# A change to a kernel

A Trainium2 kernel in Tile. Each change is traced through the code before it is run; then its result is given, and at the end why.

## The inputs

The reference program's inputs, by name, type and shape:

~~~text
x: float32 [8, 256, 56, 56]
L0_conv_w_reduce: float32 [64, 256]
L0_conv_b_reduce: float32 [64]
L0_conv_w_span: float32 [784, 64]
L0_conv_b_span: float32 [784]
L1_conv_w1: float32 [256, 256, 3, 3]
L1_conv_w2: float32 [256, 256, 3, 3]
L1_conv_g1: float32 [256]
L1_conv_b1: float32 [256]
L1_conv_g2: float32 [256]
L1_conv_b2: float32 [256]
~~~

## The kernel

This version passes the check below. Parts that the changes do not touch are left out, as marked.

~~~python
from contextlib import ExitStack
from itertools import chain
import concourse.bass as bass
import concourse.tile as tile
from concourse import mybir, bass_isa
from concourse._compat import with_exitstack
F32 = mybir.dt.float32
F32R = mybir.dt.float32r
AF = mybir.ActivationFunctionType
ALU = mybir.AluOpType
AX = mybir.AxisListType
PSUM = bass.MemoryType.PSUM
DRAM = bass.MemoryType.DRAM
SBUF = bass.MemoryType.SB
P = 128
B, C, H, W = 8, 256, 56, 56
HW = H * W
CT = C // P
K, PAD, G = 7, 3, 16
KK = K * K
CR = C // 4
GN_EPS = 1e-5
BN_EPS = 1e-5
CH = P // 2
NCQ = C // CH
GQ = G // NCQ
GP = GQ // 2
HH = H // 2
NHW = HH * W
PY, PX = 3, 8
TY, TX = 10, W // PX
NP = PY * PX
NT = 2 * (TY - 1) * TX
NE = 2 * TX
QY, QX = PY + K - 1, PX + K - 1
NQ = QY * QX
LEAD = (PY - 1) * QX + PX - 1
WL = LEAD + NQ
HQ = TY * PY + K - 1
UNITS = ((0, 3, 0), (3, 3, 0), (6, 2, 0), (8, 4, 3), (12, 4, 2), (16, 4, 3), (20, 4, 2))
NU = GP * len(UNITS)
A_COLS = (NT * NP + NE * PX) * GQ
PER_ROW = (2, 2, 2, 1, 2, 2, 1, 2, 2, 0)
NQB = 5
PLEAD = 2
ENDS = (0, TY - 2, TY - 1)
RIM_AT = 1
NCB = 4
NC = NHW // NCB
WT = 6
HT = H // 4 // 2
HR = 4 * HT
NH = HR * W
NM = HT * W
RAW = HR + 1
WP = W + 2
SCALE = 6.0
ORDER = (1, 2, 3, 4, 0, 5)
QN, QJ = 48, 3 * C // 48
QS = WT
SLOT = (0, 2, 3, 4, 5, 1)
QM, QM2 = 6, 12
@with_exitstack
def involution_tri_block_kernel(
    ctx: ExitStack, tc: tile.TileContext,
    x, x_nb, w_red, b_red, w_line, b_tile, w_all, b_all, w1, w2, g1, b1, g2, b2, grp, ident, half, rims, out,
):
    nc = tc.nc
    out = out.rearrange("b c h w -> b c (h w)")
    const = ctx.enter_context(tc.tile_pool(name="const", bufs=1))
    small = ctx.enter_context(tc.tile_pool(name="small", bufs=2))
    dram = ctx.enter_context(tc.tile_pool(name="dram", bufs=1, space=DRAM))
    def scratch(name):
        return [[dram.tile([P, HW], F32, tag=f"{name}_{b}_{t}", name=f"{name}_{b}_{t}")
                 for t in range(CT)] for b in range(B)]
    x1_d, y1_d, y2_d = scratch("x1d"), scratch("y1d"), scratch("y2d")
    wq_d = [dram.tile([P, QS * CT * 3 * C], F32, tag=f"wqd{i}", name=f"wqd{i}") for i in range(2)]
    def const_tile(shape, name):
        return const.tile(shape, F32, tag=name, name=name)
    def loaded(shape, name, src):
        t_ = const_tile(shape, name)
        nc.scalar.dma_start(t_, src)
        return t_
    grp_sb = loaded([P, P], "grp_sb", grp)
    g1_sb, b1_sb, g2_sb, b2_sb = (
        loaded([P, CT], name + "_sb", src)
        for name, src in (("g1", g1), ("b1", b1), ("g2", g2), ("b2", b2)))
    st1, st2 = (const_tile([P, CT, 2, 2 * B + 1], name) for name in ("st1", "st2"))
    nc1, nc2 = (const_tile([P, CT], name) for name in ("nc1", "nc2"))
# ... lines 90 to 92 left out
    def rstd_of(var, eps, name):
        n = var.shape[1]
        ve = small.tile([P, n], F32, tag=f"rs_ve{n}", name=f"ve_{name}")
        nc.vector.tensor_scalar(ve, var, eps, None, ALU.add)
        sq = small.tile([P, n], F32, tag=f"rs_sq{n}", name=f"sq_{name}")
        nc.scalar.activation(sq, ve, AF.Sqrt)
        r0 = small.tile([P, n], F32, tag=f"rs_r0{n}", name=f"r0_{name}")
        nc.vector.reciprocal(r0, sq)
        e = small.tile([P, n], F32, tag=f"rs_e{n}", name=f"e_{name}")
# ... lines 102 to 104 left out
        r = small.tile([P, n], F32, tag=f"rs_r{n}", name=f"r_{name}")
        nc.vector.tensor_tensor(r, r0, e, ALU.mult)
        return r
    def image_stats(st, xt, j):
        nc.vector.bn_stats(st[:, j, :], xt[:, j * NC:(j + 1) * NC])
    def group_norm_params(mv, dst, psum_tile, name, means=None):
        n = mv.shape[1]
        ps = psum_tile(f"gnp_{name}")
# ... lines 113 to 115 left out
        gm = small.tile([P, n, 2], F32, tag=f"gn_gm{n}", name=f"gm_{name}")
# ... lines 117 to 119 left out
        d = small.tile([P, n], F32, tag=f"gn_d{n}", name=f"d_{name}")
# ... lines 121 to 126 left out
        var = small.tile([P, n], F32, tag=f"gn_var{n}", name=f"var_{name}")
# ... lines 128 to 131 left out
    def batch_norm_params(stats, shift, gamma, beta, name):
        mv = small.tile([P, CT, 2], F32, tag="bn_mv", name=f"bmv_{name}")
        nc.vector.tensor_reduce(mv, stats, AX.X, ALU.add)
        nc.vector.tensor_scalar(mv, mv, 1.0 / (B * HW), None, ALU.mult)
        d = small.tile([P, CT], F32, tag="bn_d", name=f"bd_{name}")
# ... lines 137 to 146 left out
    def piece_of(pool, name):
        return pool.tile([P, (4 + QS) * QN], F32, tag="piece", bufs=2, name=f"piece_{name}")
    def paced(events):
        for r in range(max(events) + 1):
            for f in events.get(r, ()):
                f()
            yield
# ... lines 154 to 156 left out
        def col(n=1):
            n_cols[0] += n
            return cols[:, n_cols[0] - n:n_cols[0]]
# ... lines 160 to 162 left out
        held = {}
        def fetch(j):
            held[j] = piece_of(pool, name)[:, :f]
            nc.sync.dma_start(held[j], w_dram[:, j * f:(j + 1) * f])
        def seek(j):
            v = w[:, j * f:(j + 1) * f] if w is not None else held[j]
            nc.vector.tensor_reduce(mx[:, j:j + 1], v, AX.X, ALU.max)
            nc.vector.tensor_reduce(mn[:, j:j + 1], v, AX.X, ALU.min)
            if w is not None:
                nc.scalar.activation(v, v, AF.Identity, accum_out=s[:, j:j + 1])
        def add(j):
            nc.vector.tensor_reduce(s[:, j:j + 1], held.pop(j), AX.X, ALU.add)
# ... lines 175 to 184 left out
        sums, ends = col(), col(2)
# ... lines 186 to 194 left out
        ps = psum_tile(f"ends_{name}")
        nc.tensor.matmul(ps[:, P:P + 1], v[:, :P], sums, start=True, stop=True)
        nc.tensor.transpose(ps[:2, :P], ends, transposer)
        mean, top = cols[:, 0:1], mx[:, 0:1]
# ... lines 199 to 204 left out
        ps = psum_tile(f"all_{name}")
# ... lines 206 to 222 left out
        held = {}
        def part(x, k):
            return x[:, k * QN:(k + 1) * QN]
        def fetch(k):
            v = held[k] = piece_of(pool, name)
            nc.sync.dma_start(v[:, :3 * QN], w_dram[:, k * 3 * QN:(k + 1) * 3 * QN])
        def ternary(k):
            w, u = held[k][:, :3 * QN], held[k][:, 3 * QN:]
            g = u[:, :3 * QN]
            nc.vector.tensor_scalar(g, w, mean, hi, ALU.subtract, ALU.is_gt)
            nc.vector.tensor_scalar(w, w, mean, lo, ALU.subtract, ALU.is_lt)
            nc.vector.tensor_tensor(g, g, w, ALU.subtract)
            j = k % QJ
            c0, c1 = max(C, j * QN) - j * QN, min(2 * C, (j + 1) * QN) - j * QN
            if c0 < c1:
                g1 = part(u, 0)[:, c0:c1]
                nc.vector.tensor_scalar(g1, g1, 2.0, None, ALU.mult)
            nc.vector.tensor_tensor(part(w, 0), part(u, 1), part(u, 2), ALU.add)
        def planes_of(k):
            w, u = held[k][:, :3 * QN], held[k][:, 3 * QN:]
            e, f = part(w, 0), part(w, 1)
            g1, g0, g2 = (part(u, k) for k in range(3))
            nc.vector.scalar_tensor_tensor(f, g2, 4.0, g0, ALU.mult, ALU.add)
            nc.vector.tensor_tensor(part(u, 3), e, g1, ALU.add)
            nc.vector.tensor_tensor(part(u, 4), e, g1, ALU.subtract)
            nc.vector.scalar_tensor_tensor(part(u, 5), g1, 2.0, f, ALU.mult, ALU.add)
            nc.vector.scalar_tensor_tensor(part(u, 6), g1, -2.0, f, ALU.mult, ALU.add)
        def store(k):
            o = k // QJ * 3 * C + k % QJ * QN
            nc.sync.dma_start(
                bass.AP(dst[:].tensor, dst[:].offset + o,
                        [[QS * CT * 3 * C, P], [CT * 3 * C, QS], [1, QN]]),
                held.pop(k)[:, 4 * QN:])
# ... lines 256 to 261 left out
    def weights(i, k):
        w = (wqb if k in ORDER[4:] else wqa).tile([P, CT, 3, C], F32R, tag=f"wq{k}",
                                                  name=f"wq{i}_{k}")
        n = CT * 3 * C
        nc.sync.dma_start(w.rearrange("p t k o -> p (t k o)").bitcast(F32),
                          wq_d[i - 1][:, SLOT[k] * n:(SLOT[k] + 1) * n])
        return w
    def load(i, n, src_d):
        b, h = n // 2, n % 2
        raws = []
        for t in range(CT):
            raw = rawp.tile([P, RAW * W], F32, tag=f"raw{t}", name=f"raw{i}_{n}_{t}")
            r0 = h * (H - RAW)
            nc.sync.dma_start(raw, src_d[b][t][:, r0 * W:(r0 + RAW) * W])
            raws.append(raw)
        return raws
    def conv_phase(i, begun, src_d, norm, stats, shift, dst_d, follow):
        wq, raws = begun
        def temp(name, tag, bufs):
            return tmpp.tile([P, CT, HT * WP], F32, tag=tag, bufs=bufs, name=name)
        def transform(n, raws, out):
# ... lines 283 to 293 left out
            def d(k):
                return xp[:, k % 4, :, k // 4:k // 4 + HT, :].rearrange("p t r w -> p t (r w)")
            def lin(dst, x, c, y):
                nc.vector.scalar_tensor_tensor(dst, x, c, y, ALU.mult, ALU.add)
            def keep(k, r):
                hi, lo = (planes.tile([P, CT, HT * WP], F32R, tag=f"pl{j}",
                                      name=f"pl{i}_{n}_{k}_{j}") for j in range(2))
                nc.scalar.copy(hi, r)
                nc.vector.tensor_tensor(lo, r, hi.bitcast(F32), ALU.subtract)
                out[k] = [v.rearrange("p t (r w) -> p t r w", w=WP) for v in (hi, lo)]
            def tmp(name):
                return temp(f"{name}{i}_{n}", "ta", 4)
            def res(k):
                return temp(f"r{k}{i}_{n}", "tr", 4)
# ... lines 308 to 341 left out
        def statistics(n, y):
            if n == 0:
                mv = small.tile([P, CT, 2], F32, tag="sh_mv", name=f"sh_mv{i}")
                for to in range(CT):
                    st = small.tile([P, 6], F32, tag=f"sh_st{to}", name=f"sh_st{i}_{to}")
                    nc.vector.bn_stats(st, y[:, to, :NM])
                    nc.vector.bn_aggr(mv[:, to, :], st)
                nc.vector.tensor_scalar(shift, mv[:, :, 0], -1.0, None, ALU.mult)
            yield from sums(n, [y[:, to] for to in range(CT)])
        def sums(n, ys):
            for to, v in enumerate(ys):
                for j, f in enumerate((AF.Identity, AF.Square)):
                    dummy = wk.tile([P, NH], F32, tag="dummy", name=f"dummy{i}_{n}_{to}_{j}")
                    if len(v.shape) > 2:
                        dst = dummy[:, :v.shape[1] * v.shape[2]].rearrange(
                            "p (r w) -> p r w", w=v.shape[2])
                    else:
                        dst = dummy
                    nc.scalar.activation(dst, v, f, bias=shift[:, to:to + 1],
                                         accum_out=stats[:, to, j, n:n + 1])
                    yield
        def last_rows(n, y, k0, m):
            for _ in sums(n, [y[:, to].rearrange("p (r k) -> p r k", k=4 * W)
                              [:, :, k0 * W:(k0 + m) * W] for to in range(CT)]):
                pass
        def row_stats(st, y, k, j):
            for to in range(CT):
                v = y[:, to].rearrange("p (r k) -> p r k", k=4 * W)[:, :, k * W:(k + 1) * W]
                nc.vector.bn_stats(st[:, to, j], v)
        def row_sums(n, st):
            mv = st[:, :, 2, :2]
            for to in range(CT):
                nc.vector.bn_aggr(mv[:, to, :], st[:, to, :2].rearrange("p n s -> p (n s)"))
            sq = st[:, :, 2, 2]
            nc.vector.tensor_tensor(mv[:, :, 0], mv[:, :, 0], shift, ALU.add)
            nc.vector.tensor_tensor(sq, mv[:, :, 0], mv[:, :, 0], ALU.mult)
            nc.vector.tensor_tensor(mv[:, :, 1], mv[:, :, 1], sq, ALU.add)
            nc.vector.tensor_scalar(stats[:, :, :, n], mv, 2.0 * HT * W, None, ALU.mult)
        done = iter(())
        nxt, begun = {}, ({}, None)
        for _ in transform(0, raws, nxt):
# ... lines 383 to 387 left out
        for n in range(2 * B):
# ... lines 389 to 398 left out
            y = wk.tile([P, CT, NH], F32, tag="y", bufs=2, name=f"y{i}_{n}")
            yr = [y.rearrange("p o (r k w) -> p o k r w", k=4, w=W)[:, :, k] for k in range(4)]
            def row_of(k, x, c, z, op):
                for to in range(CT):
                    nc.vector.scalar_tensor_tensor(yr[k][:, to], x[:, to], c, z[:, to],
                                                   ALU.mult, op)
            def half(name):
                return wk.tile([P, CT, HT, W], F32, tag=name, name=f"{name}{i}_{n}")
            m = {}
            for k in ORDER:
                ps = ps_c.tile([P, CT, 512], F32, tag="conv", name=f"c{i}_{n}_{k}")
                for to in range(CT):
                    c, last = 0, CT * 3 * 2 - 1
                    for part in cur[k]:
                        for t in range(CT):
                            for dx in range(3):
# ... lines 415 to 417 left out
                                c += 1
                if final and follow:
                    begun[0][k] = weights(i + 1, k)
                m[k] = ps[:, :, :NM].rearrange("p o (r w) -> p o r w", w=W)
                next(done, None)
                if k in (2, 4):
                    e = half("e")
                    nc.scalar.copy(e, m[k])
                if k == 2:
                    s, d = half("s"), half("d")
# ... lines 428 to 455 left out
            for to in range(CT):
                (nc.scalar if final else nc.sync).dma_start(
                    dst_d[b][to][:, h * NH:(h + 1) * NH], y[:, to])
            done = statistics(n, y)
        return begun
    with ExitStack() as ph1:
        ps_p = ph1.enter_context(tc.tile_pool(name="ps_p", bufs=3, space=PSUM))
        ps_a = ph1.enter_context(tc.tile_pool(name="ps_a", bufs=2, space=PSUM))
        def ps_tile(name):
            return ps_p.tile([P, 2, 512], F32, tag="ps", name=name)
        def ps_one(name):
            return ps_a.tile([P, 512], F32, tag="pa", name=name)
        def ps_flat(name):
            return ps_tile(name).rearrange("p a f -> p (a f)")
        apool = ph1.enter_context(tc.tile_pool(name="apool", bufs=1))
        early = ph1.enter_context(tc.tile_pool(name="early", bufs=1))
        fix = ph1.enter_context(tc.tile_pool(name="fix", bufs=1))
        xpool = ph1.enter_context(tc.tile_pool(name="xpool", bufs=2 * NCQ - 1, side="right"))
        work = ph1.enter_context(tc.tile_pool(name="work", bufs=2))
        apool1 = ph1.enter_context(tc.tile_pool(name="apool1", bufs=1))
        def load_x(b, c, j):
            if j == 0:
                xs[b, c] = xpool.tile([P, NHW], F32, tag="x", name=f"x_{b}_{c}")
            part = slice(j * NHW // 2, (j + 1) * NHW // 2)
            nc.sync.dma_start(xs[b, c][:, part], x[b, c, :, part])
        def gn1_stats(b, c, j):
            if j == 0:
                gst1[c] = small.tile([P, NCB, 6], F32, tag="gn_st", name=f"st_{b}_{c}")
                if c == 0:
                    mvs[b] = small.tile([P, NCQ, 2], F32, tag="gn_mv", name=f"mv_{b}")
            image_stats(gst1[c], xs[b, c], j)
            if j == NCB - 1:
                nc.vector.bn_aggr(mvs[b][:, c, :], gst1[c].rearrange("p n s -> p (n s)"))
        def params(b):
            dst = small.tile([P, NCQ, 2], F32, tag="gn1", name=f"gn1_{b}")
            means = []
            yield from group_norm_params(mvs.pop(b), dst, ps_one, f"a{b}", means)
            for c in range(NCQ):
                nc.vector.tensor_scalar(
                    wrn[:, c, :].rearrange("p (i r) -> p i r", i=2),
                    wr[:, c, :].unsqueeze(1).to_broadcast([P, 2, CR]),
                    dst[:, c, 0:1], None, ALU.mult)
            scale2 = small.tile([P, NCQ, 2], F32, tag="gn1s", name=f"gn1s_{b}")
            for j in range(2):
                nc.vector.tensor_scalar(scale2[:, :, j], dst[:, :, 0], half_sb[:, j:j + 1], None,
                                        ALU.mult)
            shift = small.tile([P, NCQ], F32, tag="gn1b", name=f"gn1b_{b}")
            nc.vector.tensor_tensor(shift, dst[:, :, 1], bsum, ALU.mult)
            dg = work.tile([P, 2 * PX * (TY - 1) * TX], F32, tag="add", bufs=1,
                           name=f"dg_{b}")[:, :NCQ * P].rearrange("p (c f) -> p c f", c=NCQ)
            for c in range(NCQ):
                nc.gpsimd.tensor_scalar(dg[:, c], ident_sb, means[0][:, c, 0:1], None, ALU.mult)
            yield
            yield
            ps = ps_one(f"br_{b}")
            for c in range(NCQ):
                for i in range(2):
                    nc.tensor.matmul(ps[i * CR:(i + 1) * CR, :1], wr[:CH, c, :], dst[:CH, c, 1:2],
                                     start=(c == 0), stop=(c == NCQ - 1))
            yield
            nc.vector.tensor_tensor(brn, br, ps[:, :1], ALU.add)
            ps = ps_one(f"rim_{b}")
            nc.tensor.matmul(ps[:NQ, :NCQ * P], ones[:, :NQ], dg.rearrange("p c f -> p (c f)"),
                             start=True, stop=True)
            rim = small.tile([P, NCQ, P], F32, tag="rim", bufs=1, name=f"rim_{b}")
            nc.scalar.copy(rim[:NQ].rearrange("p c f -> p (c f)"), ps[:NQ, :NCQ * P])
            prm[b] = dst, scale2, shift, rim
        def gn2_params(b0, b1):
            yield from group_norm_params(
                mv2[:, b0:b1].rearrange("p b t s -> p (b t) s"),
                gn2h[:, b0:b1].rearrange("p b t s -> p (b t) s"), ps_one, f"gn2_{b0}")
            for h in range(2):
                rows = slice(h * CH, (h + 1) * CH)
                nc.vector.tensor_copy(gn2[rows, b0:b1], gn2h[rows, b0:b1, h::2, :])
        gst1, mvs = {}, {}
        prm, xs = {}, {}
        for c in range(NCQ):
            for j in range(2):
                load_x(0, c, j)
        def fixed(shape, name, src=None, pool=fix):
            t_ = pool.tile(shape, F32, tag=name, name=name)
            if src is not None:
                nc.scalar.dma_start(t_, src)
            return t_
        kr = [fixed([P, PX, NT + (NE if py == 0 else 0)], f"kr{py}", pool=early)
              for py in range(PY)]
        wl = fixed([P, NCQ, GP, WL], "wl", pool=early)
        bt = fixed([NQ, NCQ, GQ, NP], "bt", pool=early)
        wsum, wsx = fixed([P, G], "wsum"), fixed([P, NCQ, CH], "wsx")
        rims_sb = fixed([P, 11], "rims_sb", rims)
        bsum, ones = fixed([P, NCQ], "bsum"), fixed([P, P], "ones")
        wr, wrn = fixed([P, NCQ, CR], "wr"), fixed([P, NCQ, 2 * CR], "wrn")
        ident_sb = fixed([P, P], "ident_sb", ident)
        half_sb = fixed([P, 2], "half_sb", half)
        br, brn = fixed([P, 1], "br"), fixed([P, 1], "brn")
        for j in range(2):
            nc.scalar.dma_start(br[j * CR:(j + 1) * CR, :], b_red)
            nc.scalar.dma_start(wr[j * CH:(j + 1) * CH], w_red.rearrange("(t p) o -> p t o", p=CH))
        nc.scalar.dma_start(wl, w_line)
        nc.scalar.dma_start(bt, b_tile)
        nc.gpsimd.memset(ones, 1.0)
        nf = CT * 9 * C
        wf = apool1.tile([P, A_COLS], F32, tag="a1", name="wf")
        for j in range(2):
            o = j * nf // 2
            nc.sync.dma_start(wf[:, o:o + nf // 2], w1[:, o:o + nf // 2])
        def reduce(b, py):
            n = len(range(py, HH, PY))
            for i0 in range(0, n, TY // 2):
                m = min(TY // 2, n - i0)
                ps = ps_tile(f"pk_{b}_{py}_{i0}")
                r0 = i0 * PY + py
                for c in range(NCQ):
                    for h in range(2):
                        rows = slice(h * CH, (h + 1) * CH)
                        src = xs[b, c].rearrange("p (r w) -> p r w", w=W)
                        nc.tensor.matmul(ps[:, h, :m * W], wrn[rows, c, :],
                                         src[rows, r0:r0 + (m - 1) * PY + 1:PY, :],
                                         start=(c == 0), stop=(c == NCQ - 1))
                src = ps[:, :, :m * W].rearrange("p h (k x) -> p h x k", x=PX)
                whole = min(m, TY - 1 - i0)
                nc.scalar.activation(
                    kr[py][:, :, :NT].rearrange("p x (h k) -> p h x k", h=2)
                    [:, :, :, i0 * TX:(i0 + whole) * TX],
                    src[:, :, :, :whole * TX], AF.Identity, bias=brn)
                if whole < m:
                    nc.scalar.activation(
                        kr[py][:, :, NT:].rearrange("p x (h k) -> p h x k", h=2),
                        src[:, :, :, whole * TX:], AF.Identity, bias=brn)
        def load_q(b, c, ty):
            q = qpool.tile([P, TX, P], F32, tag="q", name=f"q_{b}_{c}_{ty}")
            nc.sync.dma_start(q[:NQ].rearrange("p k c -> p (k c)"),
                              x_nb[b, c, PY * ty * QX:PY * ty * QX + NQ, :])
            return q
        def rim_of(b, c):
            sides = work.tile([P, 2, P], F32, tag="sides", name=f"sides_{b}_{c}")
            ends = work.tile([P, 9, CH], F32, tag="ends", name=f"ends_{b}_{c}")
            rim = prm[b][3][:, c]
            for dst, k0, k1, f0, f1 in ((sides, 0, 2, 0, P), (ends[:, :3], 2, 5, 0, CH),
                                        (ends[:, 3:], 5, 11, CH, P)):
                shape = [NQ, k1 - k0, f1 - f0]
                nc.gpsimd.tensor_tensor(dst[:NQ], rims_sb[:NQ, k0:k1].unsqueeze(2).to_broadcast(shape),
                                        rim[:NQ, f0:f1].unsqueeze(1).to_broadcast(shape), ALU.mult)
            around[b, c] = sides, ends
        def fill_rim(b, c, ty):
            v = loads[b, c, ty][:NQ, ::TX - 1]
            nc.gpsimd.tensor_tensor(v, v, around[b, c][0][:NQ], ALU.add)
        def views(a):
            n = NT * GQ * NP
            return (a[:NQ, :n].rearrange("q (t f) -> q t f", t=NT),
                    a[:NQ, n:].rearrange("q (t f) -> q t f", t=NE))
        def constant(b, c):
            n = (TY - 1) * TX
            xv = xs[b, c][:, :(TY - 1) * PY * W].rearrange("p (t y w) -> p y t w", y=PY, w=W)
            scale, bias = prm[b][0][:, c, 1:2], prm[b][2][:, c:c + 1]
            for i0 in (0, 2):
                ps = ps_tile(f"ks_{b}_{c}_{i0}")
                add = work.tile([P, 2 * PX * n], F32, tag="add", bufs=1, name=f"add_{b}_{c}_{i0}")
                for i in range(2):
                    py = (i0 + i) % PY
                    k0, m = (0, n) if i0 + i < PY else (NT, TX)
                    rows = slice(i * CR, (i + 1) * CR)
                    for h in range(2):
                        nc.tensor.matmul(ps[h * CH:(h + 1) * CH, i, :PX * m], wsx[rows, c, :],
                                         kr[py][rows, :, k0 + h * m:k0 + (h + 1) * m],
                                         start=True, stop=True)
                for i in range(2):
                    py = i0 + i
                    m = n if py < PY else TX
                    v = add[:, i * PX * n:i * PX * n + PX * m].rearrange(
                        "p (t w) -> p t w", w=W)
                    nc.scalar.activation(
                        v.rearrange("p t (k x) -> p t k x", x=PX),
                        ps[:, i, :PX * m].rearrange("p (x t k) -> p t k x", x=PX, k=TX),
                        AF.Identity, bias=bias, scale=scale)
                    x_ = xv[:, py] if py < PY else xs[b, c][:, PY * (TY - 1) * W:].rearrange(
                        "p (t w) -> p t w", w=W)
                    nc.gpsimd.tensor_tensor(x_, x_, v, ALU.add)
                yield
        def generate(b, c, a):
            yield from constant(b, c)
            whole, rest = (v.rearrange("q t (g p) -> q g p t", g=GQ) for v in views(a))
            for u in range(NU):
                gp, (p0, n, na) = u // len(UNITS), UNITS[u % len(UNITS)]
                ps = ps_tile(f"pg_{b}_{c}_{u}")
                nt = NT + (NE if p0 < PX else 0)
                nv, g0 = n - na, 2 * gp
                order = list(range(nv, n)) + list(range(nv))
                for j in order:
                    py, px = (p0 + j) // PX, (p0 + j) % PX
                    o = LEAD - py * QX - px
                    for i in range(2):
                        rows = slice(i * CR, (i + 1) * CR)
                        if j < nv:
                            dst = ps[:NQ, i, j:nv * nt:nv]
                        else:
                            dst = ps[:NQ, i, j * nt:(j + 1) * nt]
                        nc.tensor.matmul(dst, wl[rows, c, gp, o:o + NQ], kr[py][rows, px, :],
                                         start=True, stop=True)
                for j in range(nv, n):
                    for i in range(2):
                        nc.scalar.activation(
                            whole[:, g0 + i, p0 + j], ps[:NQ, i, j * nt:(j + 1) * nt],
                            AF.Identity, bias=bt[:, c, g0 + i, p0 + j:p0 + j + 1])
                for dst, t0, t1 in ((whole, 0, NT), (rest, NT, nt)):
                    if t0 < t1:
                        nc.vector.tensor_tensor(
                            dst[:, g0:g0 + 2, p0:p0 + nv].rearrange("q g p t -> q g t p"),
                            ps[:NQ, :, t0 * nv:t1 * nv].rearrange("q i (t p) -> q i t p", p=nv),
                            bt[:, c, g0:g0 + 2, p0:p0 + nv].unsqueeze(2).to_broadcast(
                                [NQ, 2, t1 - t0, nv]),
                            ALU.add)
                if c == NCQ - 1 and b + 1 < B and gp == GP - 1 and p0 + n in (PX, 2 * PX, NP):
                    reduce(b + 1, (p0 + n) // PX - 1)
                yield
        def apply_row(b, c, a, ty):
            ps = ps_a.tile([P, 512], F32, tag="pa", name=f"pa_{b}_{c}_{ty}")
            q = loads.pop((b, c, ty))
            whole, rest = views(a)
            if ty < TY - 1:
                av, n, t0, t1 = whole, NP, ty * TX, (TY - 1 + ty) * TX
            else:
                av, n, t0, t1 = rest, PX, 0, TX
            for k in range(TX):
                for h, t in enumerate((t0, t1)):
                    for g in range(GP):
                        o = h * CH + g * 32
                        dst = ps[o:o + 32, k * 2 * n:(k + 1) * 2 * n]
                        src = av[:, t + k, g * 2 * n:(g + 1) * 2 * n]
                        at_end = h == (ty > 0) and ty in ENDS
                        nc.tensor.matmul(dst, q[:NQ, k, o:o + 32], src,
                                         start=True, stop=not at_end)
                        if at_end:
                            v = ENDS.index(ty) * 3 + (k > 0) + (k == TX - 1)
                            nc.tensor.matmul(dst, around[b, c][1][:NQ, v, g * 32:(g + 1) * 32], src,
                                             start=False, stop=True)
            return ps, n
        def pick_out(b, c, ty, ps, n):
            even, odd = (ps[:, :TX * 2 * n].rearrange("c (k h p) -> c k h p", k=TX, h=2)
                         [:, :, h] for h in range(2))
            inv = work.tile([P, TX, NP], F32, tag="inv", bufs=3, name=f"inv_{b}_{c}_{ty}")
            iv = inv[:, :, :n]
            scale = prm[b][1][:, c]
            nc.scalar.activation(iv, even, AF.Copy, scale=scale[:, 0:1])
            nc.vector.scalar_tensor_tensor(iv, odd, scale[:, 1:2], iv, ALU.mult, ALU.add)
            y, m = ty * PY, n // PX
            xv = xs[b, c][:, y * W:(y + m) * W].rearrange("p (y t x) -> p y t x", t=TX, x=PX)
            nc.gpsimd.tensor_tensor(
                xv, xv, iv.rearrange("p t (y x) -> p y t x", x=PX), ALU.add)
        queue = [(b, c, ty) for b in range(B) for c in range(NCQ) for ty in range(TY)]
        loads, bare, around = {}, [], {}
        def prefetch():
            if queue:
                k = queue.pop(0)
                loads[k] = load_q(*k)
                bare.append(k)
        def surround(keep=PLEAD):
            while len(bare) > keep or bare and not queue:
                fill_rim(*bare.pop(0))
        def store_x1(b, c, h):
            nc.sync.dma_start(
                x1_d[b][c // 2][c % 2 * CH:(c % 2 + 1) * CH, h * NHW:(h + 1) * NHW],
                xs[b, c][h * CH:(h + 1) * CH])
        gst = {}
        def gn2_stats(b, c, ty):
            if ty == 1:
                gst[b, c] = (small.tile([P, NCB, 6], F32, tag="gn_st2", name=f"st2_{b}_{c}"), 0)
            st, j = gst[b, c]
            while j < NCB and ((j + 1) * NC <= ty * PY * W or ty == TY):
                image_stats(st, xs[b, c], j)
                j += 1
            gst[b, c] = (st, j)
            if ty == TY:
                nc.vector.bn_aggr(mv2[:, b, c, :], st.rearrange("p n s -> p (n s)"))
        newest = {}
        def pin(start=False):
            here = nc.cur_bb.bb.instructions
            fresh = []
            for i in reversed(here):
                if newest.get("all") is i:
                    break
                fresh.append(i)
            newest["all"] = here[-1]
            for i in reversed(fresh):
                if i.engine in newest and not start:
                    tc.add_manual_dep(
                        i, newest[i.engine].name,
                        mybir.DependencyInfo(mybir.DependencyClass.NoSync,
                                             mybir.DependencyReason.DATA),
                        reason="order of the text")
                newest[i.engine] = i
        for c in range(NCQ):
            for j in range(NCB):
                gn1_stats(0, c, j)
        def matrices(m):
            return (apool if m % 2 == 0 else apool1).tile(
                [P, A_COLS], F32, tag=f"a{m % 2}", name=f"a_{m}")
        held = []
        qpool = ph1.enter_context(tc.tile_pool(name="qpool", bufs=NQB))
        pieces = ph1.enter_context(tc.tile_pool(name="pieces", bufs=1))
        for _ in range(2):
            held.append(qpool.tile([P, TX, P], F32, tag="q", name=f"sums{len(held)}"))
# ... lines 758 to 761 left out
        for dst, v in ((wsum, wv), (bsum, bv)):
# ... lines 763 to 766 left out
        for _ in params(0):
            pass
        a_next = matrices(0)
        thresholds = [pieces.tile([P, n], F32, tag=f"cols{n}", name=f"cols{n}") for n in (24, 42)]
# ... lines 771 to 773 left out
        for py in range(PY):
# ... lines 775 to 778 left out
        for _ in range(NQB):
            prefetch()
        surround(PLEAD)
        for u, _ in enumerate(generate(0, 0, a_next)):
            next(found, None)
            pin()
        for _ in found:
            pass
        quarters = [(b, c) for b in range(B) for c in range(NCQ)]
        X_AT = (0, 1, 4, 5, 7, 8, 14, 15)
        PARAMS_AT = 20
        QUANT_AT = 8
# ... lines 791 to 834 left out
        for _ in quant:
# ... lines 836 to 839 left out
        for _ in gn2_params(B - 1, B):
            pass
    with ExitStack() as ph2:
        rawp, wqa, wqb, pad, tmpp, planes, wk, ps_c = (
            ph2.enter_context(tc.tile_pool(name=name, bufs=bufs, space=space))
            for name, bufs, space in (
                ("rawp", 1, SBUF), ("wqa", 1, SBUF), ("wqb", 1, SBUF), ("pad", 1, SBUF),
                ("tmpp", 1, SBUF),
                ("planes", 8, SBUF), ("wk", 1, SBUF), ("ps_c", 4, PSUM)))
        def norm_x1(dst, src, b, t, engine):
            bias, scale = gn2[:, b, t, 1:2], gn2[:, b, t, 0:1]
            if engine is nc.scalar:
                nc.scalar.activation(dst, src, AF.Identity, bias=bias, scale=scale)
            else:
                nc.vector.tensor_scalar(dst, src, scale, bias, ALU.mult, ALU.add)
        rawp.tile([P, 16], F32, tag="space", name="space")
        begun = load(1, 0, x1_d)
        begun = {k: weights(1, k) for k in ORDER[:3]}, begun
        xp = pad.tile([P, 4, CT, HT + 1, WP], F32, tag="xp", name="xp")
        nc.gpsimd.memset(xp, 0.0)
        begun = conv_phase(1, begun, x1_d, norm_x1, st1, nc1, y1_d, True)
        sc1, bi1 = batch_norm_params(st1, nc1, g1_sb, b1_sb, "bn1")
        def norm_y1(dst, src, b, t, engine):
            bias, scale = bi1[:, t:t + 1], sc1[:, t:t + 1]
            if engine is nc.scalar:
                nc.scalar.activation(dst, src, AF.Relu, bias=bias, scale=scale)
            else:
                nc.vector.tensor_scalar(dst, src, scale, bias, ALU.mult, ALU.add)
                nc.vector.tensor_scalar(dst, dst, 0.0, None, ALU.max)
        conv_phase(2, begun, y1_d, norm_y1, st2, nc2, y2_d, False)
    sc2, bi2 = batch_norm_params(st2, nc2, g2_sb, b2_sb, "bn2")
    with ExitStack() as ph4:
        fa, fb, fc, fd = (ph4.enter_context(tc.tile_pool(name=name, bufs=1))
                          for name in ("fa", "fb", "fc", "fd"))
        homes = {"y1": (fd, fa), "y2": (fd, fb), "x1": (fd, fb, fc)}
        def home(name, j):
            k = j % len(homes[name])
            return homes[name][k].tile([P, HW], F32, tag=f"{name}{k}", name=f"{name}f_{j}")
        for j in range(B * CT):
# ... lines 879 to 882 left out
            for cols in (slice(k * f, (k + 1) * f) for k in range(n)):
                y1, y2, x1 = y1f[:, cols], y2f[:, cols], x1f[:, cols]
                for v, src in ((y1, y1_d), (y2, y2_d), (x1, x1_d)):
                    nc.sync.dma_start(v, src[b][t][:, cols])
                nc.scalar.activation(y1, y1, AF.Relu, bias=bi1[:, t:t + 1], scale=sc1[:, t:t + 1])
                nc.vector.scalar_tensor_tensor(y1, y2, sc2[:, t:t + 1], y1, ALU.mult, ALU.add)
                nc.scalar.activation(y1, y1, AF.Relu, bias=bi2[:, t:t + 1])
                nc.vector.tensor_tensor(x1, x1, y1, ALU.add)
                nc.scalar.dma_start(out[b, t * P:(t + 1) * P, cols], x1)
def kernel(x, L0_conv_w_reduce, L0_conv_b_reduce, L0_conv_w_span, L0_conv_b_span,
           L1_conv_w1, L1_conv_w2, L1_conv_g1, L1_conv_b1, L1_conv_g2, L1_conv_b2):
    import numpy as np
    import concourse.bacc as bacc
    from concourse.bass_utils import run_bass_kernel_spmd
    def per_channel(v):
        return np.ascontiguousarray(np.asarray(v).reshape(CT, P).T)
    def conv_weight(w):
        v = np.asarray(w).reshape(C, CT, P, 3, 3).transpose(2, 1, 3, 4, 0)
        return np.ascontiguousarray(
            v.reshape(P, CT, 3, QJ, QN)[:, :, [1, 0, 2]].transpose(0, 1, 3, 2, 4).reshape(P, -1))
    def by_quarter(v):
        return np.ascontiguousarray(v.reshape(B, NCQ, CH, 2, -1).transpose(0, 1, 3, 2, 4)
                                    .reshape(B, NCQ, P, -1))
    xh = np.asarray(x)
    xp = np.zeros((B, C, HQ + HH, TX * PX + K - 1), np.float32)
    xp[:, :, PAD:PAD + H, PAD:PAD + W] = xh
    s = xp.strides
    r_, x_ = np.arange(P) // QX, np.arange(P) % QX
    left, right = x_ < PAD, x_ >= QX - PAD
    top, low, low2 = r_ < PAD, r_ >= PAD + HH - PY * (TY - 2), r_ >= PAD + HH - PY * (TY - 1)
    near = np.lib.stride_tricks.as_strided(
        xp, (B, NCQ, HQ, QX, TX, 2, CH),
        (s[0], CH * s[1], s[2], s[3], PX * s[3], HH * s[2], s[1]))
    ws = np.asarray(L0_conv_w_span).reshape(NCQ, GP, 2, K, K, CR).transpose(2, 5, 0, 1, 3, 4)
    w_line = np.zeros((2, CR, NCQ, GP, WL), np.float32)
    bs = np.asarray(L0_conv_b_span).reshape(NCQ, GQ, K, K)
    w_all = np.asarray(L0_conv_w_span).reshape(G * KK, CR).T
    b_all = np.repeat(bs.transpose(1, 0, 2, 3), CH // GQ, axis=0)
    b_tile = np.zeros((QY, QX, NCQ, GQ, PY, PX), np.float32)
    for ky in range(K):
        o = LEAD + ky * QX
        w_line[..., o:o + K] = ws[..., ky, :]
        for kx in range(K):
            for py in range(PY):
                for px in range(PX):
                    b_tile[py + ky, px + kx, :, :, py, px] = bs[:, :, ky, kx]
    even = np.arange(P) // 16 % 2 == 0
    ins = {
        "x": by_quarter(xh.reshape(B, C, 2, NHW)),
        "x_nb": np.ascontiguousarray(near).reshape(B, NCQ, HQ * QX, TX * P),
        "w_red": np.ascontiguousarray(np.asarray(L0_conv_w_reduce).T),
        "b_red": np.ascontiguousarray(np.asarray(L0_conv_b_reduce).reshape(CR, 1)),
        "w_line": w_line.reshape(P, NCQ, GP, WL),
        "b_tile": b_tile.reshape(NQ, NCQ, GQ, NP),
        "w_all": np.ascontiguousarray(np.concatenate([w_all, w_all])),
        "b_all": np.ascontiguousarray(np.concatenate([b_all, b_all]).reshape(P, NCQ * KK)),
        "w1": conv_weight(L1_conv_w1),
        "w2": conv_weight(L1_conv_w2),
# ... lines 941 to 944 left out
        "grp": np.tile(np.kron(np.eye(CH // 8), np.full((8, 8), 1.0 / 16.0)),
                       (2, 2)).astype(np.float32),
        "ident": np.eye(P, dtype=np.float32),
        "half": np.stack([even, ~even], axis=1).astype(np.float32),
        "rims": np.stack([left, right] + [v for e in (top, low, low2) for v in (
            e & ~left, e, e & ~right)], axis=1).astype(np.float32),
    }
    nc = bacc.Bacc("TRN2", target_bir_lowering=False, num_devices=1)
    arrays, args = {}, []
    for name, a in ins.items():
        arrays[f"in_{name}"] = a
        args.append(nc.dram_tensor(f"in_{name}", a.shape, mybir.dt.from_np(a.dtype),
                                   kind="ExternalInput").ap())
    args.append(nc.dram_tensor("out_y", (B, C, H, W), F32, kind="ExternalOutput").ap())
    with tile.TileContext(nc) as tc:
        involution_tri_block_kernel(tc, *args)
    r = run_bass_kernel_spmd(nc, [arrays], core_ids=[0])
    return r.results[0]["out_y"]
~~~

## The check

Each version is built for the chip and then run in the instruction-level simulator with its race detector on. The run must end, and the outputs must be finite and agree with the reference within bounds. A version can fail by a data race, a semaphore race, a deadlock, NaN or inf, wrong values, a read of memory that it has not written, or a refusal by the build. The simulator fills memory that was never written with NaN and refuses most reads of bytes that still belong to an earlier tile. Tile gives a tile its slot at its first write; tiles of one tag take their slots in the order in which the code first writes them, while other ready work may be reordered; a deadlock over slots is found when the kernel is built.

## Change 1, to the kernel above

~~~diff
--- before.py
+++ after.py
@@ -34,16 +34,14 @@
 NE = 2 * TX
 QY, QX = PY + K - 1, PX + K - 1
 NQ = QY * QX
-LEAD = (PY - 1) * QX + PX - 1
-WL = LEAD + NQ
+WL = (PY - 1) * QX + PX - 1 + NQ
 HQ = TY * PY + K - 1
-UNITS = ((0, 3, 0), (3, 3, 0), (6, 2, 0), (8, 4, 3), (12, 4, 2), (16, 4, 3), (20, 4, 2))
+UNITS = ((0, 3), (3, 3), (6, 2), (8, 4), (12, 4), (16, 4), (20, 4))
 NU = GP * len(UNITS)
 A_COLS = (NT * NP + NE * PX) * GQ
 PER_ROW = (2, 2, 2, 1, 2, 2, 1, 2, 2, 0)
 NQB = 5
 PLEAD = 2
-ENDS = (0, TY - 2, TY - 1)
 RIM_AT = 1
 NCB = 4
 NC = NHW // NCB
@@ -501,19 +499,21 @@
                                         ALU.mult)
             shift = small.tile([P, NCQ], F32, tag="gn1b", name=f"gn1b_{b}")
             nc.vector.tensor_tensor(shift, dst[:, :, 1], bsum, ALU.mult)
-            dg = work.tile([P, 2 * PX * (TY - 1) * TX], F32, tag="add", bufs=1,
+            dg = work.tile([P, 2 * PX * (TY - 1) * TX], F32, tag="add",
                            name=f"dg_{b}")[:, :NCQ * P].rearrange("p (c f) -> p c f", c=NCQ)
             for c in range(NCQ):
                 nc.gpsimd.tensor_scalar(dg[:, c], ident_sb, means[0][:, c, 0:1], None, ALU.mult)
-            yield
-            yield
+            for _ in range(5):
+                yield
             ps = ps_one(f"br_{b}")
             for c in range(NCQ):
                 for i in range(2):
                     nc.tensor.matmul(ps[i * CR:(i + 1) * CR, :1], wr[:CH, c, :], dst[:CH, c, 1:2],
                                      start=(c == 0), stop=(c == NCQ - 1))
+            for _ in range(3):
+                yield
+            nc.vector.tensor_tensor(brn, br, ps[:, :1], ALU.add)
             yield
-            nc.vector.tensor_tensor(brn, br, ps[:, :1], ALU.add)
             ps = ps_one(f"rim_{b}")
             nc.tensor.matmul(ps[:NQ, :NCQ * P], ones[:, :NQ], dg.rearrange("p c f -> p (c f)"),
                              start=True, stop=True)
@@ -542,7 +542,7 @@
         wl = fixed([P, NCQ, GP, WL], "wl", pool=early)
         bt = fixed([NQ, NCQ, GQ, NP], "bt", pool=early)
         wsum, wsx = fixed([P, G], "wsum"), fixed([P, NCQ, CH], "wsx")
-        rims_sb = fixed([P, 11], "rims_sb", rims)
+        rims_sb = fixed([P, 5], "rims_sb", rims)
         bsum, ones = fixed([P, NCQ], "bsum"), fixed([P, P], "ones")
         wr, wrn = fixed([P, NCQ, CR], "wr"), fixed([P, NCQ, 2 * CR], "wrn")
         ident_sb = fixed([P, P], "ident_sb", ident)
@@ -585,21 +585,33 @@
         def load_q(b, c, ty):
             q = qpool.tile([P, TX, P], F32, tag="q", name=f"q_{b}_{c}_{ty}")
             nc.sync.dma_start(q[:NQ].rearrange("p k c -> p (k c)"),
-                              x_nb[b, c, PY * ty * QX:PY * ty * QX + NQ, :])
+                              x_nb[b, c, (HQ - QY - PY * ty) * QX:(HQ - PY * ty) * QX, :])
             return q
         def rim_of(b, c):
             sides = work.tile([P, 2, P], F32, tag="sides", name=f"sides_{b}_{c}")
-            ends = work.tile([P, 9, CH], F32, tag="ends", name=f"ends_{b}_{c}")
+            tops = work.tile([P, 3, CH], F32, tag="tops", name=f"tops_{b}_{c}")
             rim = prm[b][3][:, c]
-            for dst, k0, k1, f0, f1 in ((sides, 0, 2, 0, P), (ends[:, :3], 2, 5, 0, CH),
-                                        (ends[:, 3:], 5, 11, CH, P)):
-                shape = [NQ, k1 - k0, f1 - f0]
+            for dst, k0, k1, f1 in ((sides, 0, 2, P), (tops, 2, 5, CH)):
+                shape = [NQ, k1 - k0, f1]
                 nc.gpsimd.tensor_tensor(dst[:NQ], rims_sb[:NQ, k0:k1].unsqueeze(2).to_broadcast(shape),
-                                        rim[:NQ, f0:f1].unsqueeze(1).to_broadcast(shape), ALU.mult)
-            around[b, c] = sides, ends
+                                        rim[:NQ, :f1].unsqueeze(1).to_broadcast(shape), ALU.mult)
+            around[b, c] = sides, tops
         def fill_rim(b, c, ty):
-            v = loads[b, c, ty][:NQ, ::TX - 1]
-            nc.gpsimd.tensor_tensor(v, v, around[b, c][0][:NQ], ALU.add)
+            q = loads[b, c, ty][:NQ]
+            sides, tops = (v[:NQ] for v in around[b, c])
+            def add(v, z):
+                nc.gpsimd.tensor_tensor(v, v, z, ALU.add)
+            if ty == 0:
+                add(q[:, ::TX - 1, :CH], tops[:, ::2])
+                add(q[:, ::TX - 1, CH:], sides[:, :, CH:])
+                add(q[:, 1:TX - 1, :CH], tops[:, 1:2].to_broadcast([NQ, TX - 2, CH]))
+            else:
+                add(q[:, ::TX - 1], sides)
+        def fill_end(b, c, ty):
+            n = (QY - (PAD + HH - PY * ty)) * QX
+            if n > 0:
+                nc.scalar.copy(loads[b, c, ty][:n, :, CH:],
+                               prm[b][3][:n, c, CH:].unsqueeze(1).to_broadcast([n, TX, CH]))
         def views(a):
             n = NT * GQ * NP
             return (a[:NQ, :n].rearrange("q (t f) -> q t f", t=NT),
@@ -610,7 +622,7 @@
             scale, bias = prm[b][0][:, c, 1:2], prm[b][2][:, c:c + 1]
             for i0 in (0, 2):
                 ps = ps_tile(f"ks_{b}_{c}_{i0}")
-                add = work.tile([P, 2 * PX * n], F32, tag="add", bufs=1, name=f"add_{b}_{c}_{i0}")
+                add = work.tile([P, 2 * PX * n], F32, tag="add", name=f"add_{b}_{c}_{i0}")
                 for i in range(2):
                     py = (i0 + i) % PY
                     k0, m = (0, n) if i0 + i < PY else (NT, TX)
@@ -636,35 +648,29 @@
             yield from constant(b, c)
             whole, rest = (v.rearrange("q t (g p) -> q g p t", g=GQ) for v in views(a))
             for u in range(NU):
-                gp, (p0, n, na) = u // len(UNITS), UNITS[u % len(UNITS)]
+                gp, (p0, n) = u // len(UNITS), UNITS[u % len(UNITS)]
                 ps = ps_tile(f"pg_{b}_{c}_{u}")
                 nt = NT + (NE if p0 < PX else 0)
-                nv, g0 = n - na, 2 * gp
-                order = list(range(nv, n)) + list(range(nv))
-                for j in order:
+                g = 2 * gp
+                parts = [(whole, 0, NT)] + ([(rest, NT, nt)] if NT < nt else [])
+                for j in range(n):
                     py, px = (p0 + j) // PX, (p0 + j) % PX
-                    o = LEAD - py * QX - px
+                    o = py * QX + px
                     for i in range(2):
                         rows = slice(i * CR, (i + 1) * CR)
-                        if j < nv:
-                            dst = ps[:NQ, i, j:nv * nt:nv]
-                        else:
-                            dst = ps[:NQ, i, j * nt:(j + 1) * nt]
+                        dst = ps[:NQ, i, j:n * nt:n] if i == 0 else ps[:NQ, i, j * nt:(j + 1) * nt]
                         nc.tensor.matmul(dst, wl[rows, c, gp, o:o + NQ], kr[py][rows, px, :],
                                          start=True, stop=True)
-                for j in range(nv, n):
-                    for i in range(2):
+                for j in range(n):
+                    for dst, t0, t1 in parts:
                         nc.scalar.activation(
-                            whole[:, g0 + i, p0 + j], ps[:NQ, i, j * nt:(j + 1) * nt],
-                            AF.Identity, bias=bt[:, c, g0 + i, p0 + j:p0 + j + 1])
-                for dst, t0, t1 in ((whole, 0, NT), (rest, NT, nt)):
-                    if t0 < t1:
-                        nc.vector.tensor_tensor(
-                            dst[:, g0:g0 + 2, p0:p0 + nv].rearrange("q g p t -> q g t p"),
-                            ps[:NQ, :, t0 * nv:t1 * nv].rearrange("q i (t p) -> q i t p", p=nv),
-                            bt[:, c, g0:g0 + 2, p0:p0 + nv].unsqueeze(2).to_broadcast(
-                                [NQ, 2, t1 - t0, nv]),
-                            ALU.add)
+                            dst[:, g + 1, p0 + j], ps[:NQ, 1, j * nt + t0:j * nt + t1],
+                            AF.Identity, bias=bt[:, c, g + 1, p0 + j:p0 + j + 1])
+                for dst, t0, t1 in parts:
+                    nc.vector.tensor_tensor(
+                        dst[:, g, p0:p0 + n].rearrange("q p t -> q t p"),
+                        ps[:NQ, 0, t0 * n:t1 * n].rearrange("q (t p) -> q t p", p=n),
+                        bt[:, c, g, p0:p0 + n].unsqueeze(1).to_broadcast([NQ, t1 - t0, n]), ALU.add)
                 if c == NCQ - 1 and b + 1 < B and gp == GP - 1 and p0 + n in (PX, 2 * PX, NP):
                     reduce(b + 1, (p0 + n) // PX - 1)
                 yield
@@ -680,15 +686,10 @@
                 for h, t in enumerate((t0, t1)):
                     for g in range(GP):
                         o = h * CH + g * 32
-                        dst = ps[o:o + 32, k * 2 * n:(k + 1) * 2 * n]
-                        src = av[:, t + k, g * 2 * n:(g + 1) * 2 * n]
-                        at_end = h == (ty > 0) and ty in ENDS
-                        nc.tensor.matmul(dst, q[:NQ, k, o:o + 32], src,
-                                         start=True, stop=not at_end)
-                        if at_end:
-                            v = ENDS.index(ty) * 3 + (k > 0) + (k == TX - 1)
-                            nc.tensor.matmul(dst, around[b, c][1][:NQ, v, g * 32:(g + 1) * 32], src,
-                                             start=False, stop=True)
+                        nc.tensor.matmul(ps[o:o + 32, k * 2 * n:(k + 1) * 2 * n],
+                                         q[:NQ, k, o:o + 32],
+                                         av[:, t + k, g * 2 * n:(g + 1) * 2 * n],
+                                         start=True, stop=True)
             return ps, n
         def pick_out(b, c, ty, ps, n):
             even, odd = (ps[:, :TX * 2 * n].rearrange("c (k h p) -> c k h p", k=TX, h=2)
@@ -703,15 +704,19 @@
             nc.gpsimd.tensor_tensor(
                 xv, xv, iv.rearrange("p t (y x) -> p y t x", x=PX), ALU.add)
         queue = [(b, c, ty) for b in range(B) for c in range(NCQ) for ty in range(TY)]
-        loads, bare, around = {}, [], {}
+        loads, bare, filled, around = {}, [], [], {}
         def prefetch():
             if queue:
                 k = queue.pop(0)
                 loads[k] = load_q(*k)
                 bare.append(k)
         def surround(keep=PLEAD):
+            for k in filled:
+                fill_end(*k)
+            filled.clear()
             while len(bare) > keep or bare and not queue:
-                fill_rim(*bare.pop(0))
+                filled.append(bare.pop(0))
+                fill_rim(*filled[-1])
         def store_x1(b, c, h):
             nc.sync.dma_start(
                 x1_d[b][c // 2][c % 2 * CH:(c % 2 + 1) * CH, h * NHW:(h + 1) * NHW],
@@ -907,9 +912,9 @@
     xp = np.zeros((B, C, HQ + HH, TX * PX + K - 1), np.float32)
     xp[:, :, PAD:PAD + H, PAD:PAD + W] = xh
     s = xp.strides
-    r_, x_ = np.arange(P) // QX, np.arange(P) % QX
+    r_, x_ = (NQ - 1 - np.arange(P)) // QX, (NQ - 1 - np.arange(P)) % QX
     left, right = x_ < PAD, x_ >= QX - PAD
-    top, low, low2 = r_ < PAD, r_ >= PAD + HH - PY * (TY - 2), r_ >= PAD + HH - PY * (TY - 1)
+    top = r_ < PAD
     near = np.lib.stride_tricks.as_strided(
         xp, (B, NCQ, HQ, QX, TX, 2, CH),
         (s[0], CH * s[1], s[2], s[3], PX * s[3], HH * s[2], s[1]))
@@ -920,16 +925,16 @@
     b_all = np.repeat(bs.transpose(1, 0, 2, 3), CH // GQ, axis=0)
     b_tile = np.zeros((QY, QX, NCQ, GQ, PY, PX), np.float32)
     for ky in range(K):
-        o = LEAD + ky * QX
-        w_line[..., o:o + K] = ws[..., ky, :]
+        o = NQ - ky * QX - K
+        w_line[..., o:o + K] = ws[..., ky, ::-1]
         for kx in range(K):
             for py in range(PY):
                 for px in range(PX):
-                    b_tile[py + ky, px + kx, :, :, py, px] = bs[:, :, ky, kx]
+                    b_tile[-1 - py - ky, -1 - px - kx, :, :, py, px] = bs[:, :, ky, kx]
     even = np.arange(P) // 16 % 2 == 0
     ins = {
         "x": by_quarter(xh.reshape(B, C, 2, NHW)),
-        "x_nb": np.ascontiguousarray(near).reshape(B, NCQ, HQ * QX, TX * P),
+        "x_nb": np.ascontiguousarray(near[:, :, ::-1, ::-1]).reshape(B, NCQ, HQ * QX, TX * P),
         "w_red": np.ascontiguousarray(np.asarray(L0_conv_w_reduce).T),
         "b_red": np.ascontiguousarray(np.asarray(L0_conv_b_reduce).reshape(CR, 1)),
         "w_line": w_line.reshape(P, NCQ, GP, WL),
@@ -946,8 +951,8 @@
                        (2, 2)).astype(np.float32),
         "ident": np.eye(P, dtype=np.float32),
         "half": np.stack([even, ~even], axis=1).astype(np.float32),
-        "rims": np.stack([left, right] + [v for e in (top, low, low2) for v in (
-            e & ~left, e, e & ~right)], axis=1).astype(np.float32),
+        "rims": np.stack([left, right, top | left, top, top | right],
+                         axis=1).astype(np.float32),
     }
     nc = bacc.Bacc("TRN2", target_bir_lowering=False, num_devices=1)
     arrays, args = {}, []
~~~

### Trace

1. The hunks in order.
 - Constants: `LEAD` and `ENDS` go, `WL` keeps its value, and `UNITS` becomes pairs.
 - `params`: tag "add" goes from one buffer to two. The yields after the `dg` loop go from 2 to 5. There are 3 before the `brn` add and 1 after it.
 - `rims_sb`: 11 columns become 5.
 - `load_q`: the row range of `x_nb` is reversed.
 - `rim_of`: `ends` [P,9,64] becomes `tops` [P,3,64].
 - `fill_rim` is rewritten, and `fill_end` is new (ACT copy from `prm[b][3]` into q).
 - `constant`: "add" takes the pool's two buffers.
 - `generate`: bank 0 goes out by VectorE, bank 1 by ScalarE.
 - `apply_row`: the end matmuls go.
 - `surround`: gains the list `filled`.
 - Host: reversed neighbours, masks, `w_line` and `b_tile`.

2. Sizes: NQ=126, QX=14, LEAD was 35, and WL=35+126=161 as before. The largest window start is o=2*14+7=35 and 35+126=161, so it is in bounds. PSUM: unit (0,3) has nt=140 and 420 columns; (8,4) has nt=126 and 504. Both fit in 512.

3. Do the reversed weights match? Lane p holds flat neighbour f=125-p. For f=(py+ky)*14+px+kx the window reads w_line[p+o] = index 125-14ky-kx. The host writes at 126-14ky-7 plus (6-kx), which is 125-14ky-kx. Equal. `b_tile[-1-py-ky, -1-px-kx]` is the same reversal.

4. Does `load_q` fetch the right rows? Reversed row index is 35-row; rows 3ty..3ty+8 become 27-3ty..35-3ty, which is `HQ - QY - PY*ty` up to `HQ - PY*ty`. ty=0: 27..35. ty=5: 12..20. ty=9: 0..8. All are 126 partitions. The reversal of axes 2 and 3 of `near` is rows and columns. It matches.

5. Masks: `r_, x_` use 125-p. For ty=0, the upper channels of k=0 and 6 get top|left and top|right (`tops[:, ::2]`, shape [126,2,64]), the lower get `sides[:, :, CH:]`, the middle five get top. Shapes agree. `fill_end`: n rows = 9-(31-3ty) = 3ty-22; ty=7 gives none, ty=8 gives 2 (28 partitions), ty=9 gives 5 (70 partitions), always from partition 0. These are the old `low` (r>=7) and `low2` (r>=4). The copy overwrites the sides already added there with the same rim value. Values are right.

6. Are the new operands legal? `fill_end` is ScalarE on SBUF with a zero-step source and start partition 0. GpSimd touches only SBUF. In `generate` ScalarE reads bank 1 and VectorE bank 0 of the tile, so the engines use different banks. The two row groups of matmuls write i=0 and i=1, hence different banks, which the PSUM page of the Trainium skill requires of row tiles. All 24 positions are written: the four groups g and g+1 for gp=0,1, `rest` by units (0,3),(3,3),(6,2). Closed.

7. Space. "add" grows by 4032 bytes; `ends` to `tops` saves 2*(2304-768)=3072; `rims_sb` saves at most 24. Net growth is under 1 KiB. The total of printed pools: a0+a1 100352, x 43904, q 17920, early 19232, fix about 5260, work after about 13664, pieces about 4104, sum 204436; const and small, with 32-byte padding, come to about 6 KB, of which some tiles are unprinted. About 210.5 KB against about 212,800 bytes. No overflow shows.

8. Who else reads `rim`, and for how long? It is `small.tile([P, NCQ, P], F32, tag="rim", bufs=1`, one slot for all b. Previously its only reader was `rim_of`, which turned it into `sides` and `ends`; those own their bytes, so rim_b could be released after `rim_of(b, 3)`. Now `fill_end` reads `prm[b][3][:n, c, CH:]` at ty=8 and 9 of every quarter, (b,3) included.

9. Where is the write of rim_{b+1} in the text? `reduce(b + 1, 0)` is called inside `generate(b, 3, ...)` at gp=1, p0+n=8, and reads `brn` and `wrn` of b+1. So a right result needs params(b+1) to have reached the `brn` add by then. generate(b,3) fills the matrix that apply_row(b,3,0) reads, so it is finished before that row. `nc.scalar.copy(rim...)` comes one yield after `brn`, and `prm[b]` is set in that same step. generate(b+1,0) starts with `constant`, which reads `prm[b + 1]`; `PER_ROW` sums to 16 = 2+14 yields, with 2 in row 0, so that generator appears to run beside the rows of (b,3) from the first.

10. Where is fill_end(b,3,8)? qpool has `NQB = 5` slots, so q(b,3,8) takes the slot that q(b,3,3) leaves, after apply_row(b,3,3). Then two newer loads must come (`keep=PLEAD`), then one more `surround`. So it is in the second half of the rows of (b,3), and fill_end(b,3,9) later still. The driver loop is left out, but steps 9 and 10 rest on printed dependencies and slot counts.

11. Follow b=0. On ACT the text has: copy to rim_1 first, then fill_end(0,3,8) and fill_end(0,3,9), reading rim_0. rim_1 needs the one slot, which is released only after every accessor of rim_0, these two copies included. Could the copies move ahead? `pin` adds, for each engine, a dependency from each fresh instruction to the one before, "order of the text". It is printed at the steps of generate(0,0); its calls in the main loop are left out, though its `start` argument and its name point to use there. With it, ACT must do the rim_1 copy before fill_end(0,3,8), while the rim_1 copy waits for fill_end(0,3,8). That is a cycle, and Tile finds it at build.

12. Is the delay by the added yields a way out? From the `dg` loop, 9 yields now precede the rim copy, formerly 3. Delay beyond the start of generate(b+1,0) would leave `prm[b + 1]` missing, and delay of `brn` (8 yields, formerly 3) beyond reduce(b+1,0) would give that reduction the old `brn`, a wrong value. So the delay cannot carry the rim copy past the ends of (b,3) without another fault. How many steps the driver gives is in the left-out lines.

13. `filled`: an entry gets fill_end at the next `surround`; with the queue empty all of `bare` is filled and the next call finishes them. (7,3,9) is safe if surround goes with each row. "pa": the br tile holds one of two slots for three yields while rows use the other; slower, no cycle by itself.

14. Weighing: arithmetic, shapes and banks agree. The fault met first is the single "rim" slot, whose new late readers lie behind the next image's write on the same pinned ACT queue: a slot deadlock at build. A stale `brn` is second and depends on unseen pacing. The forecast is a deadlock.

Verdict before the run: it deadlocks (chance of passing: 24 in 100).

### Result

The version deadlocked.

~~~text
DeadlockException: Deadlock detected!
Tile rim_1_2359 (needed by I-2360, InstTensorCopy from kernel.py::521) is waiting for a slot of tag 'rim' of pool 'small' (bufs=1); all of that tag's slots are held by rim_0_285.
Tile q_0_3_2_2429 (needed by I-2430, InstDMACopy from kernel.py::587) is waiting for a slot of tag 'q' of pool 'qpool' (bufs=5); all of that tag's slots are held by q_0_2_7_2087, q_0_2_8_2152, q_0_2_9_2202, q_0_3_0_2281, q_0_3_1_2355.
Tile pa_0_2_7_2400 (needed by I-2401, InstMatmult from kernel.py::689) is waiting for a slot of tag 'pa' of pool 'ps_a' (bufs=2); all of that tag's slots are held by pa_0_2_6_2326, rim_1_2357.
If the tiles on a line above must be live at the same time, raise bufs= for their tag or give some of them another tag.
  line 964, in kernel: with tile.TileContext(nc) as tc:
~~~

## Trying a fix

Steps 8 to 11 found this. Rim_1_2359, needed by I-2360, waits for the only `rim` slot, held by rim_0_285 for the late `fill_end` reads. The q and pa lines are its queue. `tops` should carry the values: a second `rim` slot costs 2048 bytes, this 512.

~~~diff
--- before.py
+++ after.py
@@ -590,10 +590,11 @@
         def rim_of(b, c):
             sides = work.tile([P, 2, P], F32, tag="sides", name=f"sides_{b}_{c}")
-            tops = work.tile([P, 3, CH], F32, tag="tops", name=f"tops_{b}_{c}")
+            tops = work.tile([P, 4, CH], F32, tag="tops", name=f"tops_{b}_{c}")
             rim = prm[b][3][:, c]
-            for dst, k0, k1, f1 in ((sides, 0, 2, P), (tops, 2, 5, CH)):
+            for dst, k0, k1, f1 in ((sides, 0, 2, P), (tops[:, :3], 2, 5, CH)):
                 shape = [NQ, k1 - k0, f1]
                 nc.gpsimd.tensor_tensor(dst[:NQ], rims_sb[:NQ, k0:k1].unsqueeze(2).to_broadcast(shape),
                                         rim[:NQ, :f1].unsqueeze(1).to_broadcast(shape), ALU.mult)
+            nc.gpsimd.tensor_copy(tops[:NQ, 3], rim[:NQ, CH:])
             around[b, c] = sides, tops
         def fill_rim(b, c, ty):
@@ -612,5 +613,5 @@
             if n > 0:
                 nc.scalar.copy(loads[b, c, ty][:n, :, CH:],
-                               prm[b][3][:n, c, CH:].unsqueeze(1).to_broadcast([n, TX, CH]))
+                               around[b, c][1][:n, 3:4].to_broadcast([n, TX, CH]))
         def views(a):
             n = NT * GQ * NP
~~~

After the patch only `rim_of` reads `rim`, as before the change, so rim_1 no longer waits for `fill_end`. `tops` has two slots and its last reader comes before the row that once read `ends`. `tops[:, ::2]` still picks columns 0 and 2. The total grows by 512 bytes to about 211 KB against about 212,800. The remaining risks are that total, unprinted tiles included, and a stale `brn` from the added yields. A pass is likelier than not. Chance of passing: 70 in 100.

The patched version was refused by the build.

~~~text
ValueError: Not enough space for pool "pieces" with 4.03125 kb per partition, max_allocated=0 in MemoryType.SB. There was 3.6875 kb per partition left
  Pool allocated at kernel.py:761
  line 966, in kernel: involution_tri_block_kernel(tc, *args)
~~~

### A second try, on top of the first

The run stopped at space, so it leaves the first cause untested; the patch fell short on bytes. `pieces` needs 4.03125 KB: two pieces of 1920 bytes, plus 96 and 192 for the padded `cols` tiles. 3.6875 KB is left, 352 bytes too few, and the fourth column of `tops` in two slots had added 512. The trace's total missed this. `tops` is read only by `fill_rim` at ty=0, while the lower rim values live until ty=9, so one tile keeps both too long. The old `ends`, with two slots and readers up to ty=9, makes it likely that `rim_of` of the next quarter comes during the rows of this one, after this quarter's ty=0 fill. So `tops` can have one slot of 768 bytes, and a `lows` tile two of 256.

~~~diff
--- before.py
+++ after.py
@@ -590,15 +590,16 @@
         def rim_of(b, c):
             sides = work.tile([P, 2, P], F32, tag="sides", name=f"sides_{b}_{c}")
-            tops = work.tile([P, 4, CH], F32, tag="tops", name=f"tops_{b}_{c}")
+            tops = work.tile([P, 3, CH], F32, tag="tops", bufs=1, name=f"tops_{b}_{c}")
+            lows = work.tile([P, 1, CH], F32, tag="lows", name=f"lows_{b}_{c}")
             rim = prm[b][3][:, c]
-            for dst, k0, k1, f1 in ((sides, 0, 2, P), (tops[:, :3], 2, 5, CH)):
+            for dst, k0, k1, f1 in ((sides, 0, 2, P), (tops, 2, 5, CH)):
                 shape = [NQ, k1 - k0, f1]
                 nc.gpsimd.tensor_tensor(dst[:NQ], rims_sb[:NQ, k0:k1].unsqueeze(2).to_broadcast(shape),
                                         rim[:NQ, :f1].unsqueeze(1).to_broadcast(shape), ALU.mult)
-            nc.gpsimd.tensor_copy(tops[:NQ, 3], rim[:NQ, CH:])
-            around[b, c] = sides, tops
+            nc.gpsimd.tensor_copy(lows[:NQ, 0], rim[:NQ, CH:])
+            around[b, c] = sides, tops, lows
         def fill_rim(b, c, ty):
             q = loads[b, c, ty][:NQ]
-            sides, tops = (v[:NQ] for v in around[b, c])
+            sides, tops, _ = (v[:NQ] for v in around[b, c])
             def add(v, z):
                 nc.gpsimd.tensor_tensor(v, v, z, ALU.add)
@@ -613,5 +614,5 @@
             if n > 0:
                 nc.scalar.copy(loads[b, c, ty][:n, :, CH:],
-                               around[b, c][1][:n, 3:4].to_broadcast([n, TX, CH]))
+                               around[b, c][2][:n].to_broadcast([n, TX, CH]))
         def views(a):
             n = NT * GQ * NP
~~~

`tops` and `lows` take 768 + 512 = 1280 bytes against 2048, so 3.6875 KB becomes 4.4375 KB, above the 4.03125 that `pieces` needs. `rim` is still read only by `rim_of`, which removes the late reads behind the deadlock. The risks are the unprinted place of `rim_of`, now that `tops` has one slot, and a stale `brn` or another slot cycle from the later steps of `params`. They weigh less than the case for a pass. Chance of passing: 77 in 100.

The patched version passed the check.

The pass bears out both causes: once only `rim_of` reads `rim`, the deadlock is gone, and the pools fit. The patch cures the fault for the check; it was not run on a chip. `tops` gives up its second slot; where `rim_of` is called was a guess at left-out lines. Against "about 211 KB", the first patch came to 213184 bytes, 352 over. The shortage is the first patch's own: the unpatched version, which the trace summed, fitted with 160 bytes to spare.

## Why change 1 failed

The rule comes from the message: a tile's slot passes on only when its last reader has finished, and `tag="rim", bufs=1` gives every image the same one. Before the change `rim_of` alone read rim, and its products in `sides` and `ends` carried the values on; that protected the single slot.

The second fault's rule is that the pools open together share each partition's bytes, so a tile added in `work` is paid for by `pieces`, which opens last.

On a chip. The build stops while the instructions are being ordered, so no program exists and nothing reaches a chip.

The trace in hindsight. Step 8 decided it, with step 10: one rim slot, with new readers at the end of (b,3). The yield counts of step 12 and the row counts 2 and 5 of step 5 hold.

Step 7 rightly saw no overflow, but its sum of about 210.5 KB is some 2.2 KB low: the space left in the second message puts the version at 212672 bytes. That gap hid how little room a repair had. Its "saves at most 24" for `rims_sb` is false too: with the 32-byte padding the tile goes from 64 bytes to 32, which saves 32; the net growth stays under 1 KiB.

Step 11 leaned on `pin` in left-out lines; the message also prints the q and pa waits, which that step did not chain in. Step 13 looked only at the br tile's pa slot, while rim_1's PSUM tile held one in the stall. The patched version leaves both in "pa" and passes, so those slots needed no mending of their own. The stale `brn` of step 12 never showed: the patched version still reaches that add after 8 yields, and its outputs agreed with the reference.

To carry over. When a change replaces a derived copy by later reads of the source tile, check that tile's `bufs` and find where the next tile of its tag is written against the last new read. Follow through the other tags what that read must wait for. Before a repair adds a tile, count the bytes left, and split values with short and long lives into tiles of their own.
